# A change to a kernel

A Trainium2 kernel in raw Bass. Each change is traced through the code before it is run; then its result is given, and at the end why.

## The inputs

From the reference program:

~~~python
kernel_name = 'mk_adaln_d1_jaxref_r4_f00bca'
_drawn_inputs = setup_inputs
def setup_inputs(seed: int=0):
    np.random.seed(seed)
    _w = jnp.asarray
    def _L0_attn_setup():
        import jax, jax.numpy as jnp
        import numpy as np
        EPS = 1e-08
        def _combine(c1, c2):
            a1, b1 = c1
            a2, b2 = c2
            return (a1 * a2, a2 * b1 + b2)
        key = jax.random.key(seed)
        ks = jax.random.split(key, 5)
        B, S, D = (4, 512, 256)
        H = 2 * D
        x = jax.random.normal(ks[0], (B, S, D), dtype=jnp.float32)
        rms_scale = jnp.ones((D,), dtype=jnp.float32)
        split_scale = jax.random.uniform(ks[1], (D,), dtype=jnp.float32)
        W_K = jax.random.normal(ks[2], (D, H), dtype=jnp.float32) * D ** (-0.5)
        W_ugg = jax.random.normal(ks[3], (D, 3 * H), dtype=jnp.float32) * D ** (-0.5)
        W_out = jax.random.normal(ks[4], (H, D), dtype=jnp.float32) * H ** (-0.5)
        return {'x': x, 'rms_scale': rms_scale, 'split_scale': split_scale, 'W_K': W_K, 'W_ugg': W_ugg, 'W_out': W_out}
    _L0_attn_in = _L0_attn_setup()
    def _L0_ffn_setup():
        import jax, jax.numpy as jnp
        import numpy as np
        N_EMBED = 256
        FFN_HIDDEN = 1024
        NUM_EXPERTS = 8
        TOP_K = 2
        key = jax.random.key(seed)
        ks = jax.random.split(key, 8)
        d, f, E = (N_EMBED, FFN_HIDDEN, NUM_EXPERTS)
        s_d = 1.0 / np.sqrt(d)
        s_f = 1.0 / np.sqrt(f)
        return {'x': jax.random.normal(ks[0], (2, 512, d), dtype=jnp.float32), 'Wg': jax.random.uniform(ks[1], (d, E), jnp.float32, -s_d, s_d), 'bg': jax.random.uniform(ks[2], (E,), jnp.float32, -s_d, s_d), 'W1': jax.random.uniform(ks[3], (E, d, f), jnp.float32, -s_d, s_d), 'b1': jax.random.uniform(ks[4], (E, f), jnp.float32, -s_d, s_d), 'W2': jax.random.uniform(ks[5], (E, f, d), jnp.float32, -s_f, s_f), 'b2': jax.random.uniform(ks[6], (E, d), jnp.float32, -s_f, s_f)}
    _L0_ffn_in = _L0_ffn_setup()
    _L0_c = _w((lambda *s: np.random.randn(*s).astype(np.float32) * 0.05)(4, 256))
    _L0_wmod = _w((lambda *s: np.random.randn(*s).astype(np.float32) * 0.05)(256, 6 * 256) * 256 ** (-0.5))
    _d = {'L0_attn_x': _L0_attn_in['x'], 'L0_attn_rms_scale': _L0_attn_in['rms_scale'], 'L0_attn_split_scale': _L0_attn_in['split_scale'], 'L0_attn_W_K': _L0_attn_in['W_K'], 'L0_attn_W_ugg': _L0_attn_in['W_ugg'], 'L0_attn_W_out': _L0_attn_in['W_out'], 'L0_ffn_Wg': _L0_ffn_in['Wg'], 'L0_ffn_bg': _L0_ffn_in['bg'], 'L0_ffn_W1': _L0_ffn_in['W1'], 'L0_ffn_b1': _L0_ffn_in['b1'], 'L0_ffn_W2': _L0_ffn_in['W2'], 'L0_ffn_b2': _L0_ffn_in['b2'], 'L0_c': _L0_c, 'L0_wmod': _L0_wmod}
    _x0 = _d['L0_attn_x']
    _d['L0_attn_x'] = jax.random.normal(jax.random.fold_in(jax.random.key(seed), 1), (4, 1024, 256), dtype=_x0.dtype)
    del _x0
    return _d
def setup_inputs(seed=0):
    import zlib
    import numpy as np
    out = dict(_drawn_inputs(seed))
    spreads = {'L0_attn_rms_scale': (1.0, 0.6)}
    factors = {'L0_attn_split_scale': 4.433,
     'L0_attn_W_K': 8.0,
     'L0_ffn_bg': 8.0,
     'L0_ffn_b1': 25.42,
     'L0_ffn_b2': 8.0}
    for name, (base, spread) in spreads.items():
        noise = np.random.default_rng([zlib.crc32(name.encode()), seed]).standard_normal(out[name].shape)
        drawn = base * np.exp(spread * noise) if base else spread * noise
        out[name] = jnp.asarray(drawn.astype(out[name].dtype))
    for name, factor in factors.items():
        out[name] = (out[name] * factor).astype(out[name].dtype)
    return out
~~~

## The kernel

This version passes the check below. Parts that the changes do not touch are left out, as marked.

~~~python
from contextlib import ExitStack
import concourse.bass as bass
from concourse import mybir
F32 = mybir.dt.float32
F32R = mybir.dt.float32r
BF16 = mybir.dt.bfloat16
I32 = mybir.dt.int32
ALU = mybir.AluOpType
ACT = mybir.ActivationFunctionType
AX = mybir.AxisListType.X
D = 256
H = 512
E = 8
FF = 1024
NF = FF // 128
T = 512
TE = 256
MW = 8
DW = D + MW
NG = 8
NB = 4
# ... lines 22 to 27 stand in the diff
KINDS = (("k_ready", 0), ("in_gated", 2), ("scanned", 1), ("o_gated", 3))
X_LOADED = ("x_loaded0", "x_loaded1", "x_loaded2")
SEMAPHORES = (
    "x_loaded0", "x_loaded1", "x_loaded2", "wk_loaded", "wugg_loaded", "wout_loaded", "wmod_loaded", "wmod2_loaded",
    "vec_loaded", "gate_loaded", "b2_loaded0", "b2_loaded1", "const_made", "iota_made", "vec_turned", "vec_copied", "c_sigmoid",
    "c_silu", "scale_made", "mod_made", "mod0_copied", "mod_copied", "mod_guarded", "mod_written", "mod_loaded0",
    "mod_loaded1", "mod_loaded2", "zero_made", "pads_zeroed", "w_high", "w_low", "wout_gated",
    "x_stats", "x_scaled", "h_ready", "h_squared", "rms_ready", "xn_ready", "xn_turned", "xn_high", "xn_low",
    "hx_ready", "main_done", "in_gated", "k_ready", "out_gated", "u_gated", "w_ready", "scanned",
    "o_gated", "projected", "x2_ready", "x2_stored0", "x2_stored1",
    "x2_summed", "x2_mean", "x2_squared", "x2_stats", "x2_scaled", "x2_scaled_last", "h2_ready", "h2_ready_last", "h2_turned", "h2t_copied", "logits_done",
    "chosen", "ranked", "ranks_read", "places_ready", "sent0", "sent4", "sent5", "sent6", "counted", "first_bound", "second_bound",
    "total_counted", "counts_ready", "gate_diff", "gate_sigmoid", "weights_ready", "pad_places", "pads_sent0",
    "pads_sent1", "few_ready", "pads_done", "meta_made", "meta_copied", "gb_loaded", "tick_pool", "tick_sp",
    "raw_loaded0", "raw_loaded1", "split_high1", "split_high2", "split_low1", "split_low2", "rows_loaded",
    "rows_turned", "rows_high", "rows_low", "layer1_done", "gelu_done", "hidden_low", "layer2_done", "y_taken",
    "y_ready", "y_sent0", "y_sent1", "dve_a", "dve_b", "dve_c", "dve_d", "act_own", "pool_own",
)
def build(nc, x, rms, split, W_K, W_ugg, W_out, Wg, bg, W1, b1, W2, b2, c, wmod, out):
    x_rows = x.rearrange("b s d -> (b s) d")
    out_rows = out.rearrange("b s d -> (b s) d")
    Xd = nc.dram_tensor("disp_x", (SPARE + 128, DW), F32, kind="Internal").ap()
    Xm = Xd.rearrange("r (q c) -> (r q) c", c=MW)
    modd = nc.dram_tensor("mod_rows", (NB, 6 * D), F32, kind="Internal").ap()
    def rows(t, g):
        return t[g * T:(g + 1) * T, :].rearrange("(j p) d -> p j d", p=128)
    with ExitStack() as ctx:
        def sb(stack, name, shape, dt=F32):
            return stack.enter_context(nc.sbuf_tensor(name, shape, dt))
        h2all = sb(ctx, "h2all", [128, 4 * NG, DW])
        wraw0 = sb(ctx, "wraw", [128, 4096])
        mb = sb(ctx, "mb", [128, 3, 6 * D])
        x2b = sb(ctx, "x2b", [128, 2, 4, D])
        ident = sb(ctx, "ident", [128, 128])
        upper = sb(ctx, "upper", [128, 128], BF16)
        ones = sb(ctx, "ones", [128, 128], BF16)
        zcol = sb(ctx, "zcol", [128, 1])
        vrow = sb(ctx, "vrow", [76, 128])
        vT = sb(ctx, "vT", [128, 76])
        sv = sb(ctx, "sv", [128, 2])
        sgc = sb(ctx, "sgc", [128, 8])
        scT = sb(ctx, "scT", [128, 2, NB])
        wg = sb(ctx, "wg", [128, 2, E])
        bgb = sb(ctx, "bgb", [128, E])
        ioi = sb(ctx, "ioi", [128, 210], I32)
        iof = sb(ctx, "iof", [128, 210])
        bst = sb(ctx, "bst", [128, 2, 4, 6])
        mv = sb(ctx, "mv", [128, 2, 4, 2])
        nt = sb(ctx, "nt", [128, 8, 4])
        rsn = sb(ctx, "rsn", [128, 2, 2, 4])
        ss = sb(ctx, "ss", [128, 2, 4])
        rin = sb(ctx, "rin", [128, 2, 4])
        rsn2 = sb(ctx, "rsn2", [128, 2, 2, 4])
        sm2 = sb(ctx, "sm2", [128, 3, 4])
        Lg = sb(ctx, "Lg", [128, 4, E])
        mx1 = sb(ctx, "mx1", [128, 4])
        mx2 = sb(ctx, "mx2", [128, 4])
        rt = sb(ctx, "rt", [128, 4, 4, E])
        rmin = sb(ctx, "rmin", [128, 4])
        sel = sb(ctx, "sel", [128, 2, 4, E])
        selb = sb(ctx, "selb", [128, 4, E], BF16)
        csum = sb(ctx, "csum", [128, E], BF16)
        pos = sb(ctx, "pos", [128, 2, 4 * NG], I32)
        exw = sb(ctx, "exw", [128, 4, E + 1])
        sgw = sb(ctx, "sgw", [128, 4, E + 1])
        wsum = sb(ctx, "wsum", [128, 2, 4])
        prem = sb(ctx, "prem", [128, 2, MW])
        prex = sb(ctx, "prex", [128, 4, 2, E])
        prei = sb(ctx, "prei", [128, 2, E], I32)
        nf = sb(ctx, "nf", [128, 2, E])
        few = sb(ctx, "few", [128, 1], I32)
        gl = sb(ctx, "gl", [128, 1])
        base = sb(ctx, "base", [128, 2, E])
        bounds = sb(ctx, "bounds", [128, 10])
        boundi = sb(ctx, "boundi", [1, 3], I32)
        less = sb(ctx, "less", [128, 2])
        ncmp = sb(ctx, "ncmp", [128, 2, E, 14])
        kf2 = sb(ctx, "kf2", [128, 2, E])
        kpk = sb(ctx, "kpk", [128, 2], I32)
        kf = sb(ctx, "kf", [128, E])
        kf3 = sb(ctx, "kf3", [128, 4])
        nmint = sb(ctx, "nmint", [128, E], I32)
        tp = [ctx.enter_context(nc.psum_tensor(f"tp{i}", [128, 512], F32)) for i in range(2)]
        mm = [ctx.enter_context(nc.psum_tensor(f"mm{i}", [128, 512], F32)) for i in range(4)]
        yb = [ctx.enter_context(nc.psum_tensor(f"yb{i}", [128, 512], F32)) for i in range(2)]
        tokb = sb(ctx, "tokb", [128, 2], I32)
        tokn = sb(ctx, "tokn", [128, 2], I32)
        xm = sb(ctx, "xm", [128, 2, MW])
        wsl = sb(ctx, "wsl", [128, 3, 2, 2])
        wB = sb(ctx, "wB", [128, 2])
        nom = sb(ctx, "nom", [128, 2])
        b2e = sb(ctx, "b2e", [128, D])
        h2T = sb(ctx, "h2T", [128, 2, T])
        xb, hb = [None] * 3, [None] * 4
        xh, xl, wog = [None, None], [None, None], [None, None]
        SH, SL = [None, None], [None, None]
        with ExitStack() as gone:
            sqj = sb(gone, "sqj", [128, 4, D])
            wo = sb(gone, "wo", [128, 4, D])
            wog[0] = sb(gone, "wog0", [128, 4, D])
            xb[2] = sb(gone, "xb2", [128, 4, D])
            hb[0] = sb(gone, "hb0", [128, 4, D])
# ... lines 130 to 139 stand in the diff
        gbr = sb(ctx, "gbr", [128, 2, D])
        with ExitStack() as mixing:
            WH = sb(mixing, "WH", [128, 2, 2048], F32R)
            WL = sb(mixing, "WL", [128, 2, 2048], F32R)
            xh[1] = sb(mixing, "xh1", [128, 2, T], F32R)
            xl[1] = sb(mixing, "xl1", [128, 2, T], F32R)
            xb[1] = sb(mixing, "xb1", [128, 4, D])
            hb[2] = sb(mixing, "hb2", [128, 4, D])
            ob = sb(mixing, "ob", [128, T])
            og = sb(mixing, "og", [128, 2, T])
            sqk = sb(mixing, "sqk", [128, 4, D])
            wog[1] = sb(mixing, "wog1", [128, 4, D])
            hb[3] = sb(mixing, "hb3", [128, 4, D])
# ... lines 153 to 160 stand in the diff
        ytmp = sb(ctx, "ytmp", [128, 2, D])
        x2f = x2b[:, :, :, :].rearrange("p a j d -> p (a j d)")
        b2b = x2f.rearrange("p (e d) -> p e d", e=E)
        modr = x2f[0:NB, 0:6 * D]
        mtmp = x2f[0:NB, 6 * D:8 * D].rearrange("p (a d) -> p a d", a=2)
        h2f = h2all[:, :, :].rearrange("p a d -> p (a d)")
        wmod_sb = h2f[:, 0:12 * D].rearrange("p (c n) -> p c n", c=2)
        zfill = h2all[:, 31, :]
        wraw = [wraw0[:, :], h2f[:, 0:4096]]
        wat = wraw[0].rearrange("p (c n) -> p c n", c=2)
        em8 = iof[:, 0:32].rearrange("p (j e) -> p j e", j=4)
        ebase = iof[:, 32:64].rearrange("p (j e) -> p j e", j=4)
        thr = iof[:, 64:176].rearrange("p (e m) -> p e m", e=E)
        tq = iof[:, 176:178]
        nom0 = iof[:, 178:180]
        p32 = iof[:, 196:204].rearrange("p (h i) -> p h i", h=2)
        fills = iof[:, 204:207]
        rowsT = tp[0][:, :].rearrange("p (k t) -> p k t", k=2)
        dump = iof[:, 180:196].rearrange("p (j e) -> p j e", j=2)
        S = {name: ctx.enter_context(nc.semaphore("s_" + name)) for name in SEMAPHORES}
        own = {"dve_a": 0, "dve_b": 0, "dve_c": 0, "act_own": 0, "pool_own": 0}
        def past(e, name, n):
            if n > 0:
                e.wait_ge(S[name], n)
        def bc(ap, j):
            return ap.unsqueeze(1).to_broadcast([128, j, ap.shape[-1]])
        def link(e, ins, name):
            own[name] += 1
            ins.then_inc(S[name], 1)
            e.wait_ge(S[name], own[name])
        def lk(e, ins, name):
            own[name] += 1
            n = own[name]
            ins.then_inc(S[name], 1)
            yield
            e.wait_ge(S[name], n)
        def weave(*chains):
            live = list(chains)
            while live:
                for chain in list(live):
                    if next(chain, "done") == "done":
                        live.remove(chain)
        def some(n, *chains):
            for _ in range(n):
                for chain in chains:
                    next(chain, None)
        def mod(b, n):
            return mb[:, b % 3, n * D:(n + 1) * D]
        def kinds_of(part):
            return slice(0, H) if part == 0 else slice(H, 4 * H)
        def routing(g):
            return tp[0 if g < NG - 2 else 1]
        def at_logits(g):
            return routing(g)[:, 0:4 * E]
        def at_places(g):
            return routing(g)[:, 128:128 + 4 * E]
        def at_base(g):
            return routing(g)[:, 160:160 + E]
        def at_totals():
# ... lines 220 to 238 stand in the diff
            e.wait_ge(S["split_low2"], 4 * (n + 1))
        def counts_of(e):
            rs = [e.alloc_register(f"counts{h}") for h in range(2)]
            for h in range(2):
                e.reg_load(rs[h], kpk[0:1, h:h + 1])
            return rs
        def count_of(e, rs, n):
            k, half = (e.alloc_register(f"{name}{n}") for name in ("tiles", "half"))
            e.reg_alu(half, rs[n // (E // 2)], 5 * (n % (E // 2)), ALU.logical_shift_right)
            e.reg_alu(k, half, 1, ALU.logical_shift_right)
            e.reg_alu(k, k, 15, ALU.bitwise_and)
            e.reg_alu(half, half, 1, ALU.bitwise_and)
            return e.snap(k, min_val=1, max_val=CAP // TE - 1), half
        def more_tiles(e, rs, n, tile):
            k, half = count_of(e, rs, n)
            with e.Fori(0, k):
                tile(False, 2)
            with e.If_ne(half, 0):
                tile(False, 1)
        def tiles(e, rs, n, tile):
            tile(True, 2)
            more_tiles(e, rs, n, tile)
        def counter(e, engine, names):
            now = dict.fromkeys(names, 0)
            rl = {}
            def grow(name, by):
                if rl:
                    e.reg_add(rl[name], rl[name], by)
                else:
                    now[name] += by
            def due(name, by=0):
                if by:
                    grow(name, by)
                if rl:
                    e.wait_ge(S[name], rl[name])
                    if engine in ("pool", "sp"):
                        e.sem_inc(S["tick_" + engine], 1)
                elif now[name]:
                    e.wait_ge(S[name], now[name])
            def to_registers():
                for name in names:
                    r = e.alloc_register(f"{engine}_{name}")
                    e.reg_mov(r, now[name])
                    rl[name] = r
            return due, grow, to_registers
        def pads_put(e, n):
            for j in range(2):
                e.indirect_dma_start(out=Xm, out_offset=bass.IndirectOffsetOnAxis(ap=prei[:, j, n:n + 1], axis=0),
                                     in_=prem[:, j, :], in_offset=None).then_inc(S["pads_sent1" if n else "pads_sent0"], 16)
        def sp_program(e):
            def load_w1(n):
                raw = wraw[n % 2]
                e.dma_start(raw[:, 0:2048].rearrange("p (c n) -> p c n", c=2),
                            W1[n].rearrange("(c p) n -> p c n", p=128)).then_inc(S[f"raw_loaded{n % 2}"], 16)
            def load_w2(n):
                raw = wraw[n % 2]
                e.dma_start(raw[:, 2048:4096].rearrange("p (c n) -> p c n", c=NF),
                            W2[n].rearrange("(c p) n -> p c n", p=128)).then_inc(S[f"raw_loaded{n % 2}"], 16)
            e.dma_start(xb[0][:, :, :], rows(x_rows, 0)).then_inc(S["x_loaded0"], 16)
            e.dma_start(vrow[0:64, :], b1.rearrange("e (f p) -> (e f) p", p=128)).then_inc(S["vec_loaded"], 16)
            e.dma_start(vrow[64:66, :], rms.rearrange("(c p) -> c p", p=128)).then_inc(S["vec_loaded"], 16)
            e.dma_start(vrow[66:68, :], split.rearrange("(c p) -> c p", p=128)).then_inc(S["vec_loaded"], 16)
            e.dma_start(vrow[68:76, :], c.rearrange("b (c p) -> (b c) p", p=128)).then_inc(S["vec_loaded"], 16)
            e.dma_start(wmod_sb[:, :, 0:512], wmod[:, 0:512].rearrange("(c p) n -> p c n", p=128))\
                .then_inc(S["wmod_loaded"], 16)
            e.dma_start(wat[:, :, 0:H], W_K.rearrange("(c p) n -> p c n", p=128)).then_inc(S["wk_loaded"], 16)
            e.dma_start(wmod_sb[:, :, 512:1536], wmod[:, 512:1536].rearrange("(c p) n -> p c n", p=128))\
                .then_inc(S["wmod2_loaded"], 16)
            e.dma_start(wat[:, :, H:4 * H], W_ugg.rearrange("(c p) n -> p c n", p=128)).then_inc(S["wugg_loaded"], 16)
            e.dma_start(wo[:, :, :], W_out.rearrange("(c p) n -> p c n", p=128)).then_inc(S["wout_loaded"], 16)
            e.dma_start(wg[:, :, :], Wg.rearrange("(c p) n -> p c n", p=128)).then_inc(S["gate_loaded"], 16)
# ... lines 310 to 333 left out
            for g in range(NG):
# ... lines 335 to 337 left out
                if g + 3 < NG:
                    e.wait_ge(S["hx_ready"], g + 1)
# ... lines 340 to 436 left out
        def pool_program(e):
# ... lines 438 to 504 left out
            def gate_h(g):
# ... lines 506 to 511 left out
                e.tensor_tensor(hg, hg, xb[g % 3][:, :, :], ALU.add).then_inc(S["hx_ready"], 1)
# ... lines 513 to 635 left out
        def act_program(e):
            due, grow, to_registers = counter(e, "act", ("layer1_done", "layer2_done", "rows_turned"))
            def weights_high(part, k):
# ... lines 639 to 641 left out
                e.activation(WH[:, k, cols], wat[:, k, cols], ACT.Copy, scale=sv[:, k:k + 1]).then_inc(S["w_high"], 1)
            def mod_rows(n):
                e.wait_ge(S["mod_made"], n + 3)
                e.activation(modr[:, n * 512:(n + 1) * 512], mm[n][0:NB, :], ACT.Copy).then_inc(S["mod_copied"], 1)
# ... lines 646 to 659 left out
            def ln1_xn(g):
                e.wait_ge(S["rms_ready"], g + 1)
                past(e, "xn_turned", 2 * g)
                for j in range(4):
                    i = e.activation(xnb[:, j, :], hb[g % 4][:, j, :], ACT.Copy, scale=rin[:, g % 2, j:j + 1])
                i.then_inc(S["xn_ready"], 1)
            def xn_high(g):
                for k in range(2):
                    e.wait_ge(S["xn_turned"], 2 * g + k + 1)
                    past(e, "main_done", 16 * (g - 1))
                    e.activation(xh[g % 2][:, k, :], tp[k][:, :], ACT.Copy).then_inc(S["xn_high"], 1)
            def gates_in(g, hc):
# ... lines 672 to 674 left out
                link(e, e.activation(kb[:, hc, 0:1], kb[:, hc, T:T + 1] if g % 2 else zcol[:, :], ACT.Copy), "act_own")
# ... lines 676 to 708 left out
            def h2t_copy(g):
                past(e, "logits_done", g)
                for k in range(2):
                    e.wait_ge(S["h2_turned"], 2 * g + k + 1)
                    e.activation(h2T[:, k, :], tp[k][:, :], ACT.Copy).then_inc(S["h2t_copied"], 1)
            def h2t_copy_half(g, half):
                past(e, "logits_done", g)
                e.wait_ge(S["h2_turned"], 2 * g + half + 1)
                e.activation(h2T[:, :, half * 256:(half + 1) * 256], tp[1][:, :].rearrange("p (k t) -> p k t", k=2), ACT.Copy)\
# ... lines 718 to 725 left out
            def high_rows():
                due("rows_turned", 1)
                e.activation(fh[:, :, :], rowsT, ACT.Copy).then_inc(S["rows_high"], 1)
# ... lines 729 to 731 left out
            e.activation(vT[:, :], tp[0][:, 0:76], ACT.Copy).then_inc(S["vec_copied"], 1)
# ... lines 733 to 745 left out
            for g in range(NG):
# ... lines 747 to 750 left out
                if g == NG - 1:
                    e.wait_ge(S["projected"], 4 * (NG - 2))
                    e.wait_ge(S["hx_ready"], NG - 1)
# ... lines 754 to 792 left out
            def gelu(n, f, parts):
                c_ = slice(0, 128 * parts)
                due("layer1_done", 1)
                due("layer2_done", 1)
                bias = vT[:, n * NF + f:n * NF + f + 1]
# ... lines 798 to 802 left out
            e.wait_ge(S["hx_ready"], NG)
            e.activation(gl[:, :], zcol[:, :], ACT.Gelu_apprx_tanh)
            h2t_copy_half(g - 1, 0)
            for i in range(NE):
                for f in range(NF):
# ... lines 808 to 836 left out
            for n in range(E):
                def tile(first, parts):
                    for f in range(NF):
# ... lines 840 to 846 left out
        def pe_program(e):
            due, grow, to_registers = counter(e, "pe", ("hidden_low", "y_taken", "rows_loaded", "rows_low"))
            def main_part(g, hc, part):
# ... lines 850 to 855 left out
                for q in range(2 * part, 2 * part + 2):
                    emptied, kind = KINDS[q]
                    past(e, emptied, n)
                    c0 = kind * H + hc * 128
                    for k in range(2):
                        for t, (a, b) in enumerate(((WH, xh), (WH, xl), (WL, xh))):
                            i = e.matmul(mm[q][:, :], a[:, k, c0:c0 + 128], b[g % 2][:, k, :],
# ... lines 863 to 877 left out
                n = 4 * g + hc
                e.wait_ge(S["o_gated"], n + 1)
                e.wait_ge(S["wout_gated"], g // 2 + 1)
                if hc == 0:
                    past(e, "x2_ready", g)
                for j in range(4):
                    i = e.matmul(yb[j // 2][:, (j % 2) * D:(j % 2 + 1) * D], og[:, n % 2, j * 128:(j + 1) * 128],
                                 wog[(g // 2) % 2][:, hc, :], start=(hc == 0 and j % 2 == 0), stop=(hc == 3),
                                 skip_group_check=True)
                i.then_inc(S["projected"], 1)
            def turn_h2(g):
                e.wait_ge(S["h2_ready"], g + 1)
                e.wait_ge(S["xn_low"], 2 * min(g + 3, NG))
                past(e, "ranks_read", g)
                for k in range(2):
                    for j in range(4):
                        i = e.transpose(tp[k][:, j * 128:(j + 1) * 128],
                                        h2all[:, 4 * g + j, k * 128:(k + 1) * 128], ident[:, :])
                    i.then_inc(S["h2_turned"], 1)
            def turn_h2_half(g, half):
                if g == NG - 1:
                    e.wait_ge(S["h2_ready_last"], half + 1)
                    e.wait_ge(S["ranks_read"], g)
                else:
                    e.wait_ge(S["h2_ready"], g + 1)
                e.wait_ge(S["h2t_copied"], 2 * g + half)
                for k in range(2):
                    for j in range(2):
                        i = e.transpose(tp[1][:, k * 256 + j * 128:k * 256 + (j + 1) * 128],
                                        h2all[:, 4 * g + 2 * half + j, k * 128:(k + 1) * 128], ident[:, :])
                i.then_inc(S["h2_turned"], 1)
            def logits(g):
                e.wait_ge(S["h2t_copied"], 2 * g + 2)
                e.wait_ge(S["gate_loaded"], 32)
                o = at_logits(g)
                for j in range(4):
                    for k in range(2):
                        i = e.matmul(o[:, j * E:(j + 1) * E], h2T[:, k, j * 128:(j + 1) * 128], wg[:, k, :],
                                     start=(k == 0), stop=(k == 1))
                i.then_inc(S["logits_done"], 1)
            def rank(g):
                e.wait_ge(S["chosen"], g + 1)
                past(e, "counted", g)
                e.wait_ge(S["const_made"], 7)
                flat = selb[:, :, :].rearrange("p j e -> p (j e)")
                o = at_places(g)
                e.matmul(o, upper[:, :], flat, start=True, stop=False, skip_group_check=True)
                for q in range(1, 4):
                    e.matmul(o[:, E * q:4 * E], ones[:, :], flat[:, 0:E * (4 - q)], start=False, stop=False,
                             skip_group_check=True)
                i = e.matmul(o, ones[:, :], bc(csum[:, :], 4), start=False, stop=True, skip_group_check=True)
                if g in (NG - 3, NG - 2):
                    i = e.matmul(at_base(g), ones[:, :], csum[:, :], start=True, stop=True, skip_group_check=True)
                if g == NG - 1:
                    for j in range(4):
                        e.matmul(at_totals(), ones[:, :], selb[:, j, :], start=(j == 0), stop=False, skip_group_check=True)
                    i = e.matmul(at_totals(), ones[:, :], csum[:, :], start=False, stop=True, skip_group_check=True)
                i.then_inc(S["ranked"], 1)
            def turn():
                due("rows_loaded", 32)
                for k in range(2):
                    for j in range(2):
                        i = e.transpose(rowsT[:, k, j * 128:(j + 1) * 128], xin[:, j, k * 128:(k + 1) * 128], ident[:, :])
                i.then_inc(S["rows_turned"], 1)
            def layer1(n, f):
                w1h, w1l = (t[n % 2][:, 0:2048].rearrange("p (c n) -> p c n", c=2) for t in (SH, SL))
                if f >= 4:
                    due("hidden_low", 1)
                for k in range(2):
                    for t, (a, b) in enumerate(((w1h, fh), (w1h, fl), (w1l, fh))):
                        i = e.matmul(mm[f % 4][:, 0:TE], a[:, k, f * 128:(f + 1) * 128], b[:, k, :],
# ... lines 949 to 955 stand in the diff
                    for t, (a, b) in enumerate(((hh, w2h), (hh, w2l), (hl, w2h))):
                        i = e.matmul(yb[0][:, j * D:(j + 1) * D], a[:, f, j * 128:(j + 1) * 128], b[:, f, :],
                                     start=(f == 0 and j == 0 and t == 0), stop=(f == NF - 1 and t == 2),
                                     skip_group_check=True)
                i.then_inc(S["layer2_done"], 1)
            e.wait_ge(S["const_made"], 6)
            e.wait_ge(S["vec_loaded"], 64)
            e.transpose(tp[0][:, 0:76], vrow[:, :], ident[0:76, 0:76]).then_inc(S["vec_turned"], 1)
            e.wait_ge(S["c_silu"], 1)
            e.wait_ge(S["wmod_loaded"], 16)
            for to, c0 in ((mm[3], D), (yb[0], 0)):
                for k in range(2):
                    i = e.matmul(to[:, 0:D], scT[:, k, 0:1].to_broadcast([128, 128]), wmod_sb[:, k, c0:c0 + D],
                                 start=(k == 0), stop=(k == 1))
                i.then_inc(S["mod_made"], 1)
            for n in range(3):
                if n == 1:
                    e.wait_ge(S["wmod2_loaded"], 16)
                for k in range(2):
                    i = e.matmul(mm[n][0:NB, :], scT[:, k, :], wmod_sb[:, k, n * 512:(n + 1) * 512],
                                 start=(k == 0), stop=(k == 1))
                i.then_inc(S["mod_made"], 1)
            turn_xn(0)
            for g in range(NG):
                last = g == NG - 1
                main_part(g, 0, 0)
                if g >= 2:
                    turn_h2(g - 2)
                main_part(g, 0, 1)
                if g >= 1:
                    project(g - 1, 3)
                if g >= 2:
                    logits(g - 2)
                main(g, 1)
                project(g, 0)
                if g >= 2:
                    rank(g - 2)
                main(g, 2)
                project(g, 1)
                main_part(g, 3, 0)
                if last:
                    e.wait_ge(S["ranks_read"], NG - 2)
                    turn()
                else:
                    turn_xn(g + 1)
                main_part(g, 3, 1)
                project(g, 2)
                if last:
                    turn_h2_half(g - 1, 0)
            g = NG - 1
            e.sem_inc(S["layer2_done"], NF)
            e.wait_ge(S["split_low1"], 4)
            for i in range(NE):
                n = early(i)
                if i == NE0:
                    split_done(e, 1)
                due("rows_low", 1)
                for f in range(NF):
                    if i == 0 and f < 4:
                        emptied, _ = KINDS[f]
                        e.wait_ge(S[emptied], 4 * NG)
                    layer1(n, f)
                    if i == 0 and f == 1:
                        turn_h2_half(g - 1, 1)
                        project(g, 3)
                    if i == 0 and f == 3:
                        logits(g - 1)
                    if i == 0 and f == 4:
                        e.wait_ge(S["split_low2"], 4)
                        e.wait_ge(S["x2_ready"], NG)
                    if i == 1 and f == 1:
# ... lines 1027 to 1039 left out
                layer2(n, NF - 4, 2)
                turn()
                for f in range(NF - 3, NF):
# ... lines 1043 to 1046 left out
            for n in range(E):
                if n:
                    split_done(e, n)
                def tile(first, parts):
                    due("rows_low", 1)
                    lag = 4 if parts == 2 else 6
                    for f in range(NF):
# ... lines 1054 to 1058 left out
                    layer2(n, NF - lag, parts)
                    turn()
                    for f in range(NF - lag + 1, NF):
# ... lines 1062 to 1065 left out
        def dve_program(e):
# ... lines 1067 to 1100 left out
            def weights_low(part, k):
                cols = kinds_of(part)
                e.wait_ge(S["w_high"], 2 * part + k + 1)
                e.scalar_tensor_tensor(WL[:, k, cols], wat[:, k, cols], sv[:, k:k + 1], WH[:, k, cols].bitcast(F32),
                                       ALU.mult, ALU.subtract).then_inc(S["w_low"], 1)
# ... lines 1106 to 1118 left out
            def xn_low(g):
                for k in range(2):
                    e.wait_ge(S["xn_high"], 2 * g + k + 1)
                    e.tensor_tensor(xl[g % 2][:, k, :], tp[k][:, :], xh[g % 2][:, k, :].bitcast(F32), ALU.subtract)\
                        .then_inc(S["xn_low"], 1)
            def low_rows():
                due("rows_high", 1)
                e.tensor_tensor(fl[:, :, :], rowsT, fh[:, :, :].bitcast(F32), ALU.subtract).then_inc(S["rows_low"], 1)
# ... lines 1127 to 1129 left out
            def recur(g, hc):
# ... lines 1131 to 1136 left out
                e.scalar_tensor_tensor(mm[2][:, :], kb[:, hc, 1:T + 1], 1.0, mm[2][:, :], ALU.subtract, ALU.mult)\
# ... lines 1138 to 1147 left out
            def add_y(g):
                e.wait_ge(S["projected"], 4 * g + 4)
                e.wait_ge(S["hx_ready"], g + 1)
# ... lines 1151 to 1154 left out
                for j in range(4):
                    i = e.scalar_tensor_tensor(x2b[:, g % 2, j, :], hb[g % 4][:, j, :], 1.0,
                                               yb[j // 2][:, (j % 2) * D:(j % 2 + 1) * D], ALU.mult, ALU.subtract,
# ... lines 1158 to 1169 left out
            def top2(g):
# ... lines 1171 to 1175 left out
                def first(src, mx, to):
# ... lines 1177 to 1179 left out
                    yield from lk(e, e.tensor_tensor(to, em8, wide(rmin[:, :]), ALU.is_equal), "dve_b")
# ... lines 1181 to 1190 left out
                e.tensor_tensor(exw[:, :, 0:E], Lg[:, :, :], wide(m1), ALU.subtract)
                yield
                e.tensor_tensor(exw[:, :, E], m2, m1, ALU.subtract).then_inc(S["gate_diff"], 1)
# ... lines 1194 to 1239 left out
                yield from lk(e, e.tensor_tensor(rt[:, 3, :, :], rt[:, 2, :, :], sel2, ALU.mult), "dve_b")
                yield from lk(e, e.tensor_reduce(hm[:, :, D + 3], rt[:, 3, :, :], AX, ALU.add), "dve_b")
                e.tensor_copy(pos[:, :, 4 * g:4 * g + 4], hm[:, :, D + 2:D + 4].rearrange("p j q -> p q j"))\
                    .then_inc(S["places_ready"], 1)
                if g == NG - 1:
                    return
                past(e, "counted", g)
                yield from lk(e, e.tensor_reduce(kf[:, :], selb[:, :, :].rearrange("p j e -> p e j"), AX, ALU.add), "dve_b")
                e.tensor_tensor(csum[:, :], csum[:, :], kf[:, :], ALU.add).then_inc(S["counted"], 1)
            def pads_go(n0, n1):
                t, x_, v = (prex[:, q, :, n0:n1] for q in range(1, 4))
                dmp = dump[:, :, n0:n1]
                link(e, e.tensor_tensor(t, x_, dmp, ALU.subtract), "dve_a")
                link(e, e.tensor_tensor(t, t, v, ALU.mult), "dve_a")
                link(e, e.tensor_tensor(t, t, dmp, ALU.add), "dve_a")
                e.tensor_scalar(prei[:, :, n0:n1], t, float(DW // MW), float(D // MW), ALU.mult, ALU.add)\
                    .then_inc(S["pad_places"], 1)
            def pads():
                x_, v = prex[:, 2, :, :], prex[:, 3, :, :]
                link(e, e.tensor_tensor(x_, rt[:, 2, 0:2, :], tq.unsqueeze(2).to_broadcast([128, 2, E]), ALU.subtract),
                     "dve_a")
                link(e, e.tensor_tensor(v, x_, ebase[:, 0:2, :], ALU.is_ge), "dve_a")
                link(e, e.scalar_tensor_tensor(v, selb[:, 0:2, :], 0.5, v, ALU.is_lt, ALU.mult), "dve_a")
                pads_go(0, 1)
            def pads_where():
                a, x_, v = (prex[:, q, :, :] for q in (0, 2, 3))
                link(e, e.tensor_tensor(a, ebase[:, 0:2, :], bc(nf[:, 0, :], 2), ALU.add), "dve_a")
                link(e, e.tensor_tensor(a, x_, a, ALU.is_ge), "dve_a")
                link(e, e.tensor_tensor(v, v, a, ALU.mult), "dve_a")
                pads_go(1, E)
            def counts():
                yield from lk(e, e.tensor_scalar(nf[:, 1, :], nf[:, 0, :], -128.0, None, ALU.add), "dve_a")
                e.tensor_scalar(nmint[:, :], nf[:, 1, :], 0.0, None, ALU.max).then_inc(S["counts_ready"], 1)
                yield
                yield from lk(e, e.tensor_reduce(kf3[:, 2:3], nf[:, 1, :], AX, ALU.min), "dve_a")
                e.tensor_scalar(few[:, :], kf3[:, 2:3], 0.0, None, ALU.is_lt).then_inc(S["few_ready"], 1)
                yield
            def tile_counts():
                e.tensor_scalar(less[:, 0:1], bounds[:, 5:6], float(TE), None, ALU.subtract)
                yield
                yield from lk(e, e.tensor_scalar(less[:, 1:2], bounds[:, 9:10], float(CAP), None, ALU.subtract), "dve_a")
                yield from lk(e, e.tensor_tensor(nf[:, :, 0:2], nf[:, :, 0:2], bc(less[:, :], 2), ALU.subtract), "dve_a")
                yield from lk(e, e.tensor_tensor(ncmp[:, :, :, :], nf[:, :, :].unsqueeze(3).to_broadcast([128, 2, E, 14]),
                                                 thr.unsqueeze(1).to_broadcast([128, 2, E, 14]), ALU.is_gt), "dve_a")
                yield from lk(e, e.tensor_reduce(kf2[:, :, :], ncmp[:, :, :, :], AX, ALU.add), "dve_a")
                yield from lk(e, e.scalar_tensor_tensor(kf2[:, 0, :], kf2[:, 0, :], 2.0, kf2[:, 1, :], ALU.add, ALU.add), "dve_a")
                yield from lk(e, e.tensor_tensor(kf2[:, 0, :], kf2[:, 0, :], iof[:, 196:204], ALU.mult), "dve_a")
                yield from lk(e, e.tensor_reduce(kf3[:, 0:2], kf2[:, 0, :].rearrange("p (h i) -> p h i", h=2), AX, ALU.add), "dve_a")
                e.tensor_copy(kpk[:, :], kf3[:, 0:2]).then_inc(S["counts_ready"], 1)
                yield
            weave(ln1_stats(0))
            e.wait_ge(S["mod_made"], 1)
            e.tensor_scalar(mb[:, 0, D:2 * D], mm[3][:, 0:D], 1.0, None, ALU.add).then_inc(S["mod0_copied"], 1)
            e.wait_ge(S["mod_made"], 2)
            e.tensor_copy(mb[:, 0, 0:D], yb[0][:, 0:D]).then_inc(S["mod0_copied"], 1)
            e.wait_ge(S["mod0_copied"], 2)
            e.wait_ge(S["x_scaled"], 1)
            link(e, e.tensor_tensor(hb[0][:, :, :], hb[0][:, :, :], bc(mod(0, 1), 4), ALU.mult), "dve_a")
            e.tensor_tensor(hb[0][:, :, :], hb[0][:, :, :], bc(mod(0, 0), 4), ALU.add).then_inc(S["h_ready"], 1)
            weights_low(0, 0)
            weights_low(0, 1)
            weave(ln1_norm(0))
            weights_low(1, 0)
            weights_low(1, 1)
            xn_low(0)
            for g in range(NG):
                if g == 0:
                    mod_guards()
                    weave(ln1_stats(1))
                elif g + 2 < NG:
                    weave(ln1_stats(g + 2), ln1_norm(g + 1))
                elif g + 1 < NG:
# ... lines 1312 to 1317 stand in the diff
                if g >= 1:
                    add_y(g - 1)
                if g >= 2:
                    weave(top2(g - 2))
                recur(g, 1)
                if g == 0:
                    weave(ln1_norm(1), ln1_stats(2))
                weave(*([ln2_stats(g - 1)] if g >= 1 else []), *([place(g - 2), gate_weights(g - 2)] if g >= 2 else []))
                if g == 2:
                    pads()
                recur(g, 2)
                if g + 1 < NG:
                    xn_low(g + 1)
                else:
                    e.wait_ge(S["xn_turned"], 2 * NG)
                    for q in range(6, 8):
                        split_low(e, 0, q)
                    low_rows()
                    columns()
                recur(g, 3)
            a, b, c_ = (wsl[:, q, :, :] for q in range(3))
            at = xm[:, :, 2:4]
            def mark(ins):
                ins.then_inc(S["dve_d"], 1)
            def hidden(f, parts):
                w_ = slice(0, 128 * parts)
                due("gelu_done", 1)
                e.tensor_tensor(hl[:, f, w_], mm[f % 4][:, w_], hh[:, f, w_].bitcast(F32), ALU.subtract)\
                    .then_inc(S["hidden_low"], 1)
            def row_weights(f, end, following):
                if f in range(1, 6):
                    due("dve_d", 1)
                if f == 0:
                    mark(e.tensor_tensor(a, at, nom[:, :].unsqueeze(2).to_broadcast([128, 2, 2]), ALU.is_ge))
                if f == 1:
                    mark(e.scalar_tensor_tensor(b, at, end, a, ALU.is_lt, ALU.mult))
                if f == 2:
                    mark(e.tensor_tensor(c_, b, xm[:, :, 0:2], ALU.mult))
                if f == 3:
                    mark(e.tensor_reduce(wB[:, :], c_, AX, ALU.add))
                if f == 4:
                    mark(following())
                if f == 5:
                    mark(e.tensor_reduce(tokn[:, :], xm[:, :, 4].bitcast(I32).unsqueeze(2), AX, ALU.max))
            def result(b2row, parts, fresh):
                due("layer2_done", NF)
                e.tensor_tensor(ytmp[:, 0:parts, :], yb[0][:, 0:parts * D].rearrange("p (j d) -> p j d", j=parts),
                                bc(b2row, parts), ALU.add).then_inc(S["y_taken"], 1)
                due("y_taken", 1)
                for j in range(parts):
                    if not fresh:
                        due("y_sent1" if j else "y_sent0", 16)
                    mark(e.tensor_reduce(tokb[:, j:j + 1], tokn[:, j:j + 1].unsqueeze(2), AX, ALU.max))
                    due("dve_d", 1)
                    e.scalar_tensor_tensor(ysb[:, j, :], ytmp[:, j, :], wB[:, j:j + 1], gbr[:, j, :],
                                           ALU.mult, ALU.mult).then_inc(S["y_ready"], 1)
            g = NG - 1
            grow("layer2_done", NF)
            mark(e.tensor_tensor(nom[:, :], nom0, bounds[:, 0:1].to_broadcast([128, 2]), ALU.add))
            due("dve_d", 1)
            e.wait_ge(S["main_done"], 16 * NG)
            e.wait_ge(S["b2_loaded0"], 16)
            choice, spread, second = top2(g - 1), ln2_stats(g), top2(g)
            places, shares = place(g - 1), gate_weights(g - 1)
            last_places, last_shares, totals, loops = place(g), gate_weights(g), counts(), tile_counts()
            for i in range(NE):
                if i == NE0:
                    e.wait_ge(S["b2_loaded1"], 16)
                q = i + 1 if i < NE0 else i + 2
                following = NE0 if i == NE - 1 else q + 1 if i == NE0 - 1 else q
                for f in range(NF):
                    hidden(f, 2)
# ... lines 1390 to 1433 left out
            for n in range(E):
# ... lines 1435 to 1440 left out
                def tile(first, parts):
                    for f in range(NF):
# ... lines 1443 to 1489 left out
~~~

## The check

Each version is built for the chip and then run in the instruction-level simulator with its race detector on. The run must end, and the outputs must be finite and agree with the reference within bounds. A version can fail by a data race, a semaphore race, a deadlock, NaN or inf, wrong values, a read of memory that it has not written, or a refusal by the build. The simulator fills memory that was never written with NaN and refuses most reads of bytes that still belong to an earlier tile. The race detector takes semaphore waits and drains, with what follows from them, as order. Queue order serves between TensorE's matmuls and transposes, except in the row-tile case below; on another engine it does not order a compute instruction's write after an earlier compute instruction's read, whatever the distance. It also counts as data races, when nothing orders them, two engines on one PSUM bank and 32-partition quadrant, reads included; two matmuls from different row tiles of one tiling mode into one bank and quadrant; and two Pool instructions in which different Q7 cores both read or both write the same 16 partitions, the cores being counted from each operand's start partition. A wait on an engine's compute instruction covers its earlier compute instructions. Most reads of SBUF or PSUM bytes last written under another tensor's name are refused, padding included.

## Change 1, to the kernel above

~~~diff
--- before.py
+++ after.py
@@ -22,6 +22,8 @@
 TOK = NG * T
 CAP = TOK
 MAGIC = 0x5F3759DF
+LINE = 16
+W2_AT = 2048 + LINE
 NE0, NE = 5, 8
 SPARE = E * CAP + E * 256
 SENT = 16 * 8
@@ -130,10 +132,11 @@
             hb[1] = sb(gone, "hb1", [128, 4, D])
             xb[0] = sb(gone, "xb0", [128, 4, D])
             xnb = sb(gone, "xnb", [128, 4, D])
+            sb(gone, "line0", [128, LINE])
             xh[0] = sb(gone, "xh0", [128, 2, T], F32R)
             xl[0] = sb(gone, "xl0", [128, 2, T], F32R)
-        SH[0] = sb(ctx, "SH0", [128, 4096], F32R)
-        SL[0] = sb(ctx, "SL0", [128, 4096], F32R)
+        SH[0] = sb(ctx, "SH0", [128, 4096 + 2 * LINE], F32R)
+        SL[0] = sb(ctx, "SL0", [128, 4096 + 2 * LINE], F32R)
         xin = sb(ctx, "xin", [128, 2, DW])
         fh = sb(ctx, "fh", [128, 2, TE], F32R)
         fl = sb(ctx, "fl", [128, 2, TE], F32R)
@@ -153,8 +156,9 @@
             kb = sb(mixing, "kb", [128, 4, T + 1])
             sgi = sb(mixing, "sgi", [128, 2, T])
             cy = sb(mixing, "cy", [128, 4])
-        SH[1] = sb(ctx, "SH1", [128, 4096], F32R)
-        SL[1] = sb(ctx, "SL1", [128, 4096], F32R)
+        sb(ctx, "line1", [128, LINE])
+        SH[1] = sb(ctx, "SH1", [128, 4096 + 2 * LINE], F32R)
+        SL[1] = sb(ctx, "SL1", [128, 4096 + 2 * LINE], F32R)
         hl = sb(ctx, "hl", [128, NF, TE], F32R)
         hh = sb(ctx, "hh", [128, NF, TE], F32R)
         ysb = sb(ctx, "ysb", [128, 2, D])
@@ -220,19 +224,23 @@
             return tp[1][:, 256:256 + E]
         def early(i):
             return 0 if i < NE0 else 1
+        def split_at(q):
+            c0 = q * 512 if q < 4 else W2_AT + (q - 4) * 512
+            return slice(c0, c0 + 512)
         def split_high(e, n, q):
             r = slice(q * 512, (q + 1) * 512)
+            to = SH[n % 2][:, split_at(q)]
             if q in (0, 4):
                 e.wait_ge(S[f"raw_loaded{n % 2}"], 32 * (n // 2 + 1))
             done = S["split_high1" if q < 4 else "split_high2"]
             if q < 4 and n >= 2:
-                e.tensor_copy(SH[n % 2][:, r], wraw[n % 2][:, r]).then_inc(done, 1)
+                e.tensor_copy(to, wraw[n % 2][:, r]).then_inc(done, 1)
             else:
-                e.activation(SH[n % 2][:, r], wraw[n % 2][:, r], ACT.Copy).then_inc(done, 1)
+                e.activation(to, wraw[n % 2][:, r], ACT.Copy).then_inc(done, 1)
         def split_low(e, n, q):
             r = slice(q * 512, (q + 1) * 512)
             e.wait_ge(S["split_high1" if q < 4 else "split_high2"], 4 * n + q % 4 + 1)
-            e.tensor_tensor(SL[n % 2][:, r], wraw[n % 2][:, r], SH[n % 2][:, r].bitcast(F32), ALU.subtract)\
+            e.tensor_tensor(SL[n % 2][:, split_at(q)], wraw[n % 2][:, r], SH[n % 2][:, split_at(q)].bitcast(F32), ALU.subtract)\
                 .then_inc(S["split_low1" if q < 4 else "split_low2"], 1)
         def split_done(e, n):
             e.wait_ge(S["split_low1"], 4 * (n + 1))
@@ -949,7 +957,7 @@
                                      start=(k == 0 and t == 0), stop=(k == 1 and t == 2))
                 i.then_inc(S["layer1_done"], 1)
             def layer2(n, f, parts):
-                w2h, w2l = (t[n % 2][:, 2048:4096].rearrange("p (c n) -> p c n", c=NF) for t in (SH, SL))
+                w2h, w2l = (t[n % 2][:, W2_AT:W2_AT + 2048].rearrange("p (c n) -> p c n", c=NF) for t in (SH, SL))
                 if f >= 4:
                     due("hidden_low", 1)
                 for j in range(parts):
@@ -1312,6 +1320,7 @@
                     weave(ln1_norm(g + 1))
                 else:
                     e.wait_ge(S["x2_ready"], NG - 2)
+                    e.wait_ge(S["hx_ready"], NG - 1)
                     for q in range(4):
                         split_low(e, 0, q)
                 recur(g, 0)
~~~

### Trace

**Step 1. The hunks.**
- `LINE = 16`, `W2_AT = 2064`: a gap of 16 fp32 elements (64 bytes per partition).
- `line0` (64 B) goes between `xnb` and `xh0`. `SH0`, `SL0` grow to 4128 elements (16512 B). `xin`, `fh`, `fl`, `gbr` and all of `mixing` move.
- `line1` (64 B) goes before `SH1`, which grows as does `SL1`. `hl`, `hh`, `ysb`, `ytmp` move.
- `split_at(q)` gives the column slice in SH/SL; `wraw` keeps `r`.
- `layer2` reads from `W2_AT`.
- DVE gains `e.wait_ge(S["hx_ready"], NG - 1)` before `split_low(e, 0, 0..3)`.

**Step 2. Indices.** q=0..3 gives 0:512 up to 1536:2048. q=4 gives 2064:2576, q=7 gives 3600:4112, inside 4128. `layer1` reads 0:2048, and `layer2` reads 2064:4112, which is 8 by 256. The eight slices cover exactly that. Elements 2048:2064 and 4112:4128 are written by nobody and read by no printed line. Both operands of `split_low` stay 512 wide, and the dtypes are unchanged.

**Step 3. Bytes of the first overlay, from the start of `gone`.** sqj 0, wo 4096, wog0 8192, xb2 12288, hb0 16384, hb1 20480, xb0 24576, xnb 28672, line0 32768, xh0 32832, xl0 36928 to 41024.
After the stack closes: SH0 0–16512, SL0 16512–33024, xin 33024–35136, fh to 37184, fl to 39232, gbr to 41280.
New contacts of used slices:
- SH0 q5 10304–12352 enters xb2 by 64 B; q7 14400–16448 enters hb0 by 64 B.
- SL0 q1 18560–20608 enters hb1; q3 22656–24704 enters xb0 by 128 B; q5 26816–28864 enters xnb; q7 30912–32960 crosses line0 and enters xh0 by 128 B.

**Step 4. Can ACT write SH0 q7 while DVE still reads hb0?** hb0 serves g=0 and g=4, so its last printed reader is `add_y(4)`. At g=7 ACT has `e.wait_ge(S["projected"], 4 * (NG - 2))`, value 24, reached by `project(5, 3)`. Earlier on PE, `project(5, 0)` took `past(e, "x2_ready", g)` with 5, which is `add_y(4)` finished. That chain orders the write. The ACT split calls are in left-out lines; the printed waits stand at the head of that branch. For q5, xb2 last served g=5, whose `gate_h(5)` gives hx_ready 6, and ACT waits for 7.

**Step 5. DVE slices q0..3 at g=7.** q1 touches hb1, last read by `add_y(5)`: x2_ready 6 is the existing wait `NG - 2`. q3 touches xb0, which served g=0, 3, 6. Its last reader is `e.tensor_tensor(hg, hg, xb[g % 3]...)` for g=6, the seventh increment of `hx_ready`. The added wait for 7 is exactly that count, so the new overlap is matched by the new wait.

**Step 6. Does the added wait deadlock?** Next on DVE is `recur(7, 0)`. Could `gate_h(6)` need that? Pool's order is left out. But `split_low(0, 0)` already waits `split_high1` ≥ 1 ahead of `recur(7, 0)`, and ACT shows its own wait for hx_ready 7 at the start of g=7. If the ACT splits follow that wait, as wog0's reuse suggests, DVE was already held behind hx_ready 7 and no cycle is added. Only Pool increments hx_ready in the printed lines, so the threshold is unambiguous.

**Step 7. SL0 q5 over xnb.** The issuer of q4 and q5 is in left-out lines. xnb's last reader is `turn_xn(7)`, run by PE in iteration 6. `split_low` q5 waits for `split_high2` from ACT; ACT's `xn_high(7)` waits `xn_turned` 16. If `xn_high(7)` precedes ACT's splits, the order carries over. DVE's `xn_low(7)`, placed in its iteration 6, shows it belongs to that iteration. This is likely rather than fully printed.

**Step 8. SL0 q7 over xh0.** xh0's last use is main(6). DVE issues q7 after `recur(7, 2)`, which works on `mm[2]` written by main(7, 2). PE matmuls complete in program order, as the Trainium skill's page "TensorE: Matmul & The Clock Gate" states, so main(6) has ended. The exact wait in `recur` is left out, though any ordered use of that bank needs one.

**Step 9. xin, fh, fl, gbr.** xin stays wholly in xh0, and fl in xl0. fh now covers 256 B of xl0 instead of 64; `high_rows` waits `rows_turned`, set by PE after `main_part(7, 3, 0)`, so main(6) is over. gbr still covers xl0, and its last 256 B lie past `gone` and before `mixing`.

**Step 10. Second overlay, from `mixing`.** WH 0, WL 16384, xh1 32768, xl1 36864, xb1 40960, hb2 45056, ob 49152, og 51200–55296. After: SH1 64–16576, SL1 16576–33088, hl to 41280, hh to 49472, ysb to 51520, ytmp to 53568.
- SH1 q7 reaches 128 B into WL and SL1 q7 256 B into xh1. Both are operands of main(7), as WH and WL already were; the same end of main covers them.
- hl f=7 (40256–41280) enters xb1: `hidden` waits `gelu_done`, and ACT waited `hx_ready` NG before any gelu.

**Step 11. hh f=3 is a fresh question.** It is 44352–45376 and now enters hb2 by 320 B, where hb2 formerly began with f=4. PE's x2_ready NG wait comes only at f=4. Is `add_y(6)` finished for f=3? `project(7, 0)` waited x2_ready 7, which is `add_y(6)`, before any `layer1`; gelu waits `layer1_done`. Ordered. hh f=7 enters ob: PE waits `o_gated` 32 at f=3, before layer1's f=7.

**Step 12. ysb over og.** ysb[:, 1] takes 320 B of og[:, 0]; `project(7, 2)` and `project(7, 3)` both precede `layer2` on PE, and `result` waits `layer2_done`.

**Step 13. Space.** Persistent tensors before `gone` sum to 89608 B; plus 41280 and mixing's 79904 gives 210792. The SBUF page of the Trainium skill gives about 208 KiB usable. Rounding each tensor up to 32 B adds 536, giving 211328, so about 1500 remain. The later set ends at 53568, below 79904, so it does not raise the peak.

**Step 14. Weighing.** No printed line shows an unordered access, an unwritten read or a cycle. The riskiest new access is SL0 q3 over xb0, closed by the added wait on `hx_ready` 7; next are SL0 q5 over xnb, whose order rests partly on unseen placement, and hh f=3 over hb2, closed by `past(e, "x2_ready", g)` in `project(7, 0)`. The forecast is a pass, the residual risk being a race at an unseen split call.

Verdict before the run: it passes the check (chance of passing: 85 in 100).

### Result

The version passed the check. It also gave the right result on a Trainium2 chip.

## Why change 1 passed

A near version failed with a data race:

~~~text
RaceCondition: Single-core race (core 0)
WRITE(SL0) without proper synchronization with prior op READ(xb0) which is Pool instruction #110, but this WRITE is only synchronized with Pool instructions through #104.
Prior Instruction I-1418 :  PL TensorTensor wait:S[s_pool_own]>=19 out=[dt.float32@hb2_set:[[1024, 128], [1, 1024]]] in=[dt.float32@hb2_set:[[1024, 128], [1, 1024]], dt.float32@xb0_set:[[1024, 128], [1, 1024]]] op=AluOpType.add  update:S[s_hx_ready]++1
[cut]
~~~

From that version to this one:

~~~diff
--- before.py
+++ after.py
@@ -1321,4 +1321,5 @@
                 else:
                     e.wait_ge(S["x2_ready"], NG - 2)
+                    e.wait_ge(S["hx_ready"], NG - 1)
                     for q in range(4):
                         split_low(e, 0, q)
~~~

The riskiest place is `SL[0]`, which lies over the buffers of `gone`. Counted from the start of `gone`, the two gaps in `SH0` move `SL0` to byte 16512. Slice q=3 then covers 22656–24704, and its last 128 bytes lie in `xb0`, which starts at 24576. In the kernel before the change the slice ended exactly at 24576.

`xb[0]` serves g = 0, 3 and 6. Its last reader is Pool's `e.tensor_tensor(hg, hg, xb[g % 3][:, :, :], ALU.add)` for g=6, the seventh increment of `hx_ready`. `e.wait_ge(S["x2_ready"], NG - 2)` reaches only `add_y(5)`, hence `hx_ready` 6. The added `e.wait_ge(S["hx_ready"], NG - 1)` asks for seven.

The near version lacks only that line. Its message names I-1418, the add into `hb2` reading `xb0`: g=6 is the only g using both. The `SL0` write was ordered with Pool through #104, while the read is #110. The message does not name the slice; q=3 is likely. The rule comes from the check: another engine's write after a read needs a semaphore wait that covers the read. The remaining shifts rest on waits partly in left-out lines; the run found no race there.

The trace in hindsight. Step 5 decided it: q=3, 128 bytes into `xb0`, `hx_ready` 7 and the added wait, as the message confirms.

Step 6 is false in its conditional support: "DVE was already held behind hx_ready 7". The near run shows otherwise: the `SL0` write was covered only through Pool #104, before read #110, so the `split_high1` waits carried no such order. The finding of no deadlock still holds by the result.

The byte offsets, overlaps and the 210792 total recount correctly. Steps 4, 6 and 7 leaned on left-out ACT or Pool placement, step 8 on a left-out wait in `recur`. The pass settles those doubts for the simulator; on the chip the output was also right.

To carry over. When padding shifts buffers that reuse freed memory, recompute each written slice's byte range against the old tensors, and check that the writer's waits count the last reader of every tensor newly touched.
